# A change to a kernel

A Trainium2 kernel in raw Bass for eight cores. Each change is traced through the code before it is run; then its result is given, and at the end why.

## The inputs

From the reference program:

~~~python
kernel_name = 'mk_adj_seq_d4_adj_128_a8b0b7'
~~~

The reference program's inputs, by name, type and shape, before any split over the cores:

~~~text
x: float32 [8, 2048, 128]
adj: int32 [2048, 2048]
L0_gnn_W: float32 [128, 128]
L0_gnn_a_src: float32 [128]
L0_gnn_a_dst: float32 [128]
L0_gnn_ln_gamma: float32 [128]
L0_gnn_ln_beta: float32 [128]
L1_gnn_Wq: float32 [128, 128]
L1_gnn_Wk: float32 [128, 128]
L1_gnn_Wv: float32 [128, 128]
L1_gnn_Wo: float32 [128, 128]
L1_gnn_bo: float32 [128]
L1_gnn_ln1_g: float32 [128]
L1_gnn_ln1_b: float32 [128]
L1_gnn_W1: float32 [128, 256]
L1_gnn_b1: float32 [256]
L1_gnn_W2: float32 [256, 128]
L1_gnn_b2: float32 [128]
L1_gnn_ln2_g: float32 [128]
L1_gnn_ln2_b: float32 [128]
L2_gnn_Wq: float32 [128, 128]
L2_gnn_Wk: float32 [128, 128]
L2_gnn_Wv: float32 [128, 128]
L2_gnn_Wo: float32 [128, 128]
L2_gnn_bo: float32 [128]
L2_gnn_ln1_g: float32 [128]
L2_gnn_ln1_b: float32 [128]
L2_gnn_W1: float32 [128, 256]
L2_gnn_b1: float32 [256]
L2_gnn_W2: float32 [256, 128]
L2_gnn_b2: float32 [128]
L2_gnn_ln2_g: float32 [128]
L2_gnn_ln2_b: float32 [128]
L3_gnn_W: float32 [128, 128]
L3_gnn_a_src: float32 [128]
L3_gnn_a_dst: float32 [128]
L3_gnn_ln_gamma: float32 [128]
L3_gnn_ln_beta: float32 [128]
~~~

## The kernel

This version passes the check below. Parts that the changes do not touch are left out, as marked.

~~~python
import numpy as np
import concourse.bass as bass
from concourse import mybir
from contextlib import ExitStack
F32 = mybir.dt.float32
I32 = mybir.dt.int32
BF16 = mybir.dt.bfloat16
ONE_HOT = mybir.dt.float8e4
ALU = mybir.AluOpType
ACT = mybir.ActivationFunctionType
AX = mybir.AxisListType
CORES = 8
P = 128
N, D = 2048, 128
RT = N // P
HEADS, HD = 8, 16
FFN = 2 * D
FC = FFN // P
C = 10
EDGES = C * P
NARROW, NARROW_C = 2, 8
CUTS = {10: (0, 4, 7, 10), 9: (0, 3, 6, 9), 8: (0, 3, 6, 8), 7: (0, 3, 5, 7), 6: (0, 2, 4, 6)}
WIDE = 4
FIRST_LOADS, LATER_LOADS = 2 * 3, 2 * 2 + 2 * 14
GS = 2
GROUPS = RT // GS
PER_TILE = len(CUTS[C]) - 1
PER_GROUP = GS * PER_TILE
CHUNKS = RT * PER_TILE
W2 = GS * D
G = GS * HEADS
IDLE_PRODUCTS = 8
RING = 6
BLK = 64
NBLK = N // BLK
COL_OFS, COL_LOC, TABW = NBLK, NBLK + 1, NBLK + 2
BIG = 2.0 ** 100
TINY = 1.0e-30
SLOPE = 0.2
EPS = 1e-5
SCALE = float(HD) ** -0.5
HW = D + 2
VW = D + HEADS
ARENA = 32000
KINDS = ("gat", "tf", "tf", "gat")
def width(t):
    return C if t < RT - NARROW else NARROW_C
def cols_of(t, k):
    return range(*CUTS[width(t)][k:k + 2])
def after(eng, sem, value):
    if value > 0:
        eng.wait_ge(sem, value)
class Semaphores:
    def __init__(self, nc):
        self.nc, self.made, self.phase = nc, {}, 0
    def get(self, name):
        if name not in self.made:
            self.made[name] = self.nc.alloc_semaphore(f"{name}_phase{self.phase}")
        return self.made[name]
    def renew(self):
        if self.made:
            self.nc.clear_and_free_semaphores(list(self.made.values()))
            self.nc.all_engine_barrier()
        self.made, self.phase = {}, self.phase + 1
class Steps:
    def __init__(self, eng, sem):
        self.eng, self.sem, self.n = eng, sem, 0
    def done(self, ins):
        ins.then_inc(self.sem, 1)
        self.n += 1
        return self.n
    def wait(self):
        after(self.eng, self.sem, self.n)
    def then(self, ins):
        self.done(ins)
        self.wait()
def build(nc, a, out, layers=4):
    ctx = ExitStack()
    with ctx:
        def sb(name, shape, dt=F32):
            return ctx.enter_context(nc.sbuf_tensor(name, shape, dt))
        sems = Semaphores(nc)
        sem = sems.get
        starts = nc.dram_tensor("starts", (GROUPS, G, EDGES + 2), BF16).ap()
        kv = {L: nc.dram_tensor(f"kv{L}", (N, 2 * D), F32).ap() for L, kind in enumerate(KINDS) if kind == "tf"}
        ident = sb("ident", [P, P])
        ident_low = sb("ident_low", [P, P], BF16)
        ones = sb("ones", [P, P])
        below = sb("below", [P, P])
        eps_col = sb("eps_col", [P, 1])
        fits = sb("fits", [P, 1], I32)
        x = sb("x", [P, RT, D])
        spread_bits = sb("spread_bits", [P, RT, EDGES], ONE_HOT)
        select_bits = sb("select_bits", [P, RT, C, P], ONE_HOT)
        neighbour = sb("neighbour", [P, RT, C], I32)
        q_parts = sb("q_parts", [P, RT, 3, D], BF16)
        w = {}
        for L, kind in enumerate(KINDS):
            if kind == "tf":
                w[L] = dict(qkv=sb(f"wqkv{L}", [P, 3 * D]), wo=sb(f"wo{L}", [P, D]), w1=sb(f"w1{L}", [P, FFN]),
                            w2=sb(f"w2{L}", [P, FC, D]), b1=sb(f"b1{L}", [P, FC]), rows=sb(f"rows{L}", [1, 2, D]),
                            gb=sb(f"gb{L}", [P, 4, D]))
            else:
                w[L] = dict(w=sb(f"w{L}", [P, HW]), av=sb(f"av{L}", [P, 2]), turned=sb(f"wt{L}", [P, D]),
                            dst=sb(f"dst{L}", [P, P]), gb=sb(f"gb{L}", [P, 2, D]))
        arena = sb("arena", [P, ARENA])
        def carve(*shapes):
            at, views = 0, []
            for shape in shapes:
                size = int(np.prod(shape))
                v = arena[:, at:at + size]
                names = "abcd"[:len(shape)]
                if len(shape) > 1:
                    v = v.rearrange(f"p ({' '.join(names)}) -> p {' '.join(names)}", **dict(zip(names[:-1], shape)))
                views.append(v)
                at += size
            assert at <= ARENA, (at, ARENA)
            return views
        pair = [ctx.enter_context(nc.psum_tensor(f"pair{i}", [P, 1024], F32)) for i in range(2)]
        bank = [pair[i // 2][:, i % 2 * 512:(i % 2 + 1) * 512] for i in range(4)] + [ctx.enter_context(nc.psum_tensor(f"bank{i}", [P, 512], F32))[:] for i in range(4, 8)]
        e = dict(nc=nc, a=a, out=out, sem=sem, kv=kv, ident=ident, ident_low=ident_low, ones=ones, below=below,
                 eps_col=eps_col, fits=fits, x=x, spread_bits=spread_bits, select_bits=select_bits,
                 starts=starts, neighbour=neighbour, q_parts=q_parts, w=w, carve=carve, pair=pair, bank=bank)
        graph_attention(e, 0, True, layers == 1)
        sems.renew()
        for L in (1, 2):
            if L < layers:
                transformer(e, L, layers == L + 1)
                sems.renew()
        if layers == 4:
            graph_attention(e, 3, False, True)
            sems.renew()
    return nc
class Projection:
    def __init__(self, e, L, kind, views, banks, sem):
        self.e, self.kind, self.L, self.banks = e, kind, L, banks
        self.deep = len(banks)
        self.w = e["w"].get(L)
        self.x_turned, self.rest, self.stage, self.h, self.sj = views
        new = lambda name: sem(f"project_{name}")
        self.turned, self.copied, self.product, self.high = new("turned"), new("copied"), new("product"), new("high")
        self.rested, self.middle, self.split, self.staged = new("rested"), new("middle"), new("split"), new("staged")
        self.stored = [new("stored0"), new("stored1")]
    def turn_pe(self, pe, g, x_ready, value):
        if self.kind == "out":
            return
        A = self.banks[g % self.deep][0]
        pe.wait_ge(x_ready, value)
        after(pe, self.staged, g - self.deep + 1)
        after(pe, self.rested, g - self.deep + 1 if self.kind == "tf" else 0)
        for b in range(GS):
            tr = pe.transpose(A[:, b * P:(b + 1) * P], self.e["x"][:, GS * g + b, :], self.e["ident"][:])
        tr.then_inc(self.turned, 1)
    def turn_act(self, act, g):
        if self.kind == "out":
            return
        act.wait_ge(self.turned, g + 1)
        after(act, self.product, g - self.deep + 1)
        act.copy(self.x_turned[g % self.deep], self.banks[g % self.deep][0][:, 0:W2]).then_inc(self.copied, 1)
    def multiply_pe(self, pe, g):
        if self.kind == "out":
            return
        A, Bk = self.banks[g % self.deep]
        x_turned = self.x_turned[g % self.deep]
        pe.wait_ge(self.copied, g + 1)
        if self.kind == "tf":
            for b in range(GS):
                lhs = x_turned[:, b * P:(b + 1) * P]
                pe.matmul(A[:, W2 + b * D:W2 + (b + 1) * D], lhs, self.w["qkv"][:, 0:D], start=True, stop=True)
                mm = pe.matmul(Bk[:, b * 2 * D:(b + 1) * 2 * D], lhs, self.w["qkv"][:, D:3 * D], start=True, stop=True)
        else:
            for b in range(GS):
                pe.matmul(Bk[:, b * HW:(b + 1) * HW], x_turned[:, b * P:(b + 1) * P], self.w["w"][:], start=True, stop=True)
            mm = pe.matmul(A[:, W2:2 * W2], self.w["dst"][:], x_turned, start=True, stop=True)
        mm.then_inc(self.product, 1)
    def evacuate_act(self, act, g):
        if self.kind == "out":
            return
        A, Bk = self.banks[g % self.deep]
        act.wait_ge(self.product, g + 1)
        if self.kind == "tf":
            q = self.e["q_parts"][:, GS * g:GS * g + GS, 0, :]
            act.copy(q, A[:, W2:2 * W2].rearrange("p (b d) -> p b d", b=GS)).then_inc(self.high, 1)
            after(act, self.stored[g % 2], 16 * GS * (g // 2))
            act.copy(self.stage[:, g % 2, :], Bk).then_inc(self.staged, 1)
        else:
            act.copy(self.h[:, GS * g:GS * g + GS, :], Bk[:, 0:GS * HW].rearrange("p (b n) -> p b n", b=GS))
            act.copy(self.sj[:, g * W2:(g + 1) * W2], A[:, W2:2 * W2]).then_inc(self.staged, 1)
    def rest_dve(self, v, g):
        if self.kind != "tf":
            return
        v.wait_ge(self.high, g + 1)
        after(v, self.split, g)
        parts = self.e["q_parts"][:, GS * g:GS * g + GS]
        v.tensor_tensor(self.rest.rearrange("p (b d) -> p b d", b=GS),
                        self.banks[g % self.deep][0][:, W2:2 * W2].rearrange("p (b d) -> p b d", b=GS), parts[:, :, 0, :],
                        ALU.subtract).then_inc(self.rested, 1)
    def middle_act(self, act, g):
        if self.kind != "tf":
            return
        act.wait_ge(self.rested, g + 1)
        act.copy(self.e["q_parts"][:, GS * g:GS * g + GS, 1, :], self.rest.rearrange("p (b d) -> p b d", b=GS)
                 ).then_inc(self.middle, 1)
    def low_dve(self, v, g):
        if self.kind != "tf":
            return
        v.wait_ge(self.middle, g + 1)
        parts = self.e["q_parts"][:, GS * g:GS * g + GS]
        v.tensor_tensor(parts[:, :, 2, :], self.rest.rearrange("p (b d) -> p b d", b=GS), parts[:, :, 1, :],
                        ALU.subtract).then_inc(self.split, 1)
    def store_sp(self, sp, g, x_ready, value):
        if self.kind == "tf":
            sp.wait_ge(self.staged, g + 1)
            for b in range(GS):
                t = GS * g + b
                sp.dma_start(self.e["kv"][self.L][t * P:(t + 1) * P, :], self.stage[:, g % 2, b * 2 * D:(b + 1) * 2 * D]
                             ).then_inc(self.stored[g % 2], 16)
        if self.kind == "out":
            sp.wait_ge(x_ready, value)
            rows = self.e["out"][GS * g * P:GS * (g + 1) * P, :].rearrange("(b p) d -> p b d", p=P)
            sp.dma_start(rows, self.e["x"][:, GS * g:GS * g + GS, :]).then_inc(self.stored[g % 2], 16)
    def all_stored(self, sp):
        if self.kind != "gat":
            for s in range(2):
                sp.wait_ge(self.stored[s], 16 * (GS if self.kind == "tf" else 1) * (GROUPS // 2))
class Norm:
    def __init__(self, e, sem, name, gb, gamma, y, views, rooms=1):
        self.e, self.gamma, self.beta, self.y, self.rooms = e, gb[:, gamma, :], gb[:, gamma + 1, :], y, rooms
        self.normal, self.stats, self.mv, self.sd, self.rs = views
        self.s = {k: sem(f"{name}_{k}") for k in ("added", "counted", "moments", "roots", "inverted", "centred", "out")}
    def moments_dve(self, v, g):
        for b in range(GS):
            ins = v.bn_stats(self.stats[:, b, :], self.y(g, b))
        ins.then_inc(self.s["counted"], 1)
        v.wait_ge(self.s["counted"], g + 1)
        for b in range(GS):
            ins = v.bn_aggr(self.mv[:, GS * (g % self.rooms) + b, :], self.stats[:, b, :])
        ins.then_inc(self.s["moments"], 1)
    def root_act(self, act, g):
        act.wait_ge(self.s["moments"], g + 1)
        act.activation(self.sd, self.mv[:, :, 1], ACT.Sqrt, bias=self.e["eps_col"][:, 0:1]).then_inc(self.s["roots"], 1)
# ... lines 242 to 256 left out
def graph_attention(e, L, first, last):
    nc, a, sem, carve, bank, pair = e["nc"], e["a"], e["sem"], e["carve"], e["bank"], e["pair"]
    ident, ones, x, w = e["ident"], e["ones"], e["x"], e["w"][L]
    follow = "out" if last else "tf"
    SCORES, TURNED, ROOMS = (3, 6, 2) if first else (5, 8, 2)
    TURN = bank[0:3] if first else bank[0:3] + bank[4:7]
    SUMS = bank[3:4] if first else [bank[3], bank[7]]
# ... lines 264 to 279 left out
    LOWERED = 1 + (GROUPS if first else 1)
# ... lines 281 to 283 left out
    def has(k, lag=0):
        return 0 <= k - lag < RT
    def has_group(g):
        return 0 <= g < GROUPS
    LAG = 1 if first else 2
    copied = sem("copied")
    def copy_quarter(act, q):
        act.wait_ge(p_turned, q + 1)
        after(act, gathered, q - TURNED + 1)
        act.copy(turned[:, q % TURNED, :], TURN[q % len(TURN)]).then_inc(copied, 1)
    def load_weights(eng, layers, loaded, parts=(0, 1)):
        def rows(src):
            return src.rearrange("(a n) -> a n", a=1)
        for Lk in layers:
            pre, wk = f"L{Lk}_gnn_", e["w"][Lk]
            if KINDS[Lk] == "gat":
                loads = [(wk["w"][:, 0:D], a[pre + "W"])]
                loads += [(wk["av"][:, k:k + 1], a[pre + m].rearrange("(p a) -> p a", a=1)) for k, m in enumerate(("a_src", "a_dst"))]
                gb = ("ln_gamma", "ln_beta")
            else:
                loads = [(wk["qkv"][:, k * D:(k + 1) * D], a[pre + m]) for k, m in enumerate(("Wq", "Wk", "Wv"))]
                loads += [(wk["wo"][:], a[pre + "Wo"]), (wk["w1"][:], a[pre + "W1"]),
# ... lines 306 to 309 left out
            norms = [(wk["gb"][:, k, :], rows(a[pre + m]).broadcast_to([P, D])) for k, m in enumerate(gb)]
            for dst, src in (loads if 0 in parts else []) + (norms if 1 in parts else []):
                eng.dma_start(dst, src).then_inc(loaded, 16)
    if first:
# ... lines 314 to 336 left out
        QUADS = PER_TILE
        select_turn = lambda t, k: QUADS * (t + max(t - 1, 0) // GS) + k
        start_turn = lambda g, k: QUADS * (min(GS * (g + 1) + 1, RT) + g) + k
    with nc.Block() as block:
        @block.sync
        def _(sp):
            def load(t):
                after(sp, bias_made, t - 1)
                sp.dma_start(adj_rows[:, t % 2, :], adj_tile(t)).then_inc(adj_in[t % 2], 16)
# ... lines 346 to 369 left out
        def _(g):
            if first:
                any_dt = dict(allow_small_or_imprecise_dtypes=True)
                g.memset(ones[:], 1.0)
                g.memset(e["eps_col"][:], EPS)
                g.memset(s["start_row"], 0.0).then_inc(const_made, 1)
                g.wait_ge(const_made, 1)
                g.affine_select(out=ident[:], in_=ones[:], compare_op=ALU.is_equal, fill=0.0, base=0,
                                pattern=[[-1, P]], channel_multiplier=1).then_inc(const_made, 1)
                g.affine_select(out=e["below"][:], in_=ones[:], compare_op=ALU.is_gt, fill=0.0, base=0,
                                pattern=[[1, P]], channel_multiplier=-1)
                g.affine_select(out=s["keep64"].rearrange("p (t b) -> p t b", b=BLK),
                                in_=ones[:, 0:1].broadcast_to([P, C * BLK]).rearrange("p (t b) -> p t b", b=BLK),
                                compare_op=ALU.is_gt, fill=0.0, base=0, pattern=[[0, C], [1, BLK]], channel_multiplier=0)
                g.memset(s["ones_blk"], 1.0)
                g.iota(s["iota2"], pattern=[[2, EDGES]], base=1, channel_multiplier=0, **any_dt)
                g.iota(s["edge_id"], pattern=[[P, C]], base=0, channel_multiplier=1, **any_dt)
                g.iota(tab[:, :, COL_LOC:COL_LOC + 1], pattern=[[0, RT], [0, 1]], base=1, channel_multiplier=1, **any_dt)
                g.wait_ge(const_made, 2)
                g.tensor_copy(e["ident_low"][:], ident[:]).then_inc(const_made, 1)
            def gather_blocks(t):
                g.wait_ge(gidx_made, t + 1)
                after(g, blk_read, t - 2)
                for c in range(width(t)):
                    g.indirect_dma_start(out=s["ablk"][:, t % 3, c, :], out_offset=None, in_=adj_blocks,
                                         in_offset=bass.IndirectOffsetOnAxis(ap=s["gidx"][:, t % 4, c:c + 1], axis=0)
                                         ).then_inc(blk_in[t % 3], 16)
# ... lines 397 to 400 left out
        def _(pe):
            if first:
# ... lines 403 to 409 left out
                for k, Lk in enumerate((0, 3)):
                    mm = pe.matmul(bank[1][:, 2 * k:2 * k + 2], e["w"][Lk]["turned"][:], e["w"][Lk]["av"][:], start=True, stop=True)
                mm.then_inc(wa_made, 1)
                own_turn(1)
# ... lines 414 to 420 left out
            def prefix_sums(t):
                pe.wait_ge(counted, t + 1)
                after(pe, table_made, t)
                after(pe, tab_read, t - 2)
                pe.matmul(bank[5][:, 352:353], e["below"][:], tab[:, t, NBLK - 1:NBLK], start=True, stop=True)
                pe.matmul(bank[5][:, 353:354], ones[:], tab[:, t, NBLK - 1:NBLK], start=True, stop=True).then_inc(prefix, 1)
            def look_up(t):
                pe.wait_ge(onehot_made, t + 1)
                after(pe, tab_read, t)
                pe.wait_ge(table_made, min(t + 3, RT))
                for c in range(width(t)):
                    lhs = spread_bits[:, t, c * P:(c + 1) * P]
                    pe.matmul(bank[5][:, c * TABW:(c + 1) * TABW], lhs, s["hi"][:, t, :], start=True, stop=False)
                    mm = pe.matmul(bank[5][:, c * TABW:(c + 1) * TABW], lhs, s["lo"][:, t, :], start=False, stop=True)
                mm.then_inc(tab_ready, 1)
                for k in range(QUADS):
                    after(pe, turn_read, select_turn(t, k))
                    for c in cols_of(t, k):
                        at = (c - cols_of(t, k)[0]) * P
                        mm = pe.matmul(bank[4][:, at:at + P], spread_bits[:, t, c * P:(c + 1) * P],
                                       e["ident_low"][:], start=True, stop=True)
                    mm.then_inc(turn_full, 1)
            def turn_starts(g):
                pe.wait_ge(flags_made, GS * g + GS)
                for k in range(QUADS):
                    pe.wait_ge(turn_read, start_turn(g, k))
                    for c in cols_of(GS * g, k):
                        at = (c - cols_of(GS * g, k)[0]) * P
                        tr = pe.transpose(bank[4][0:G, at:at + P],
                                          s["flags"][:, g % 2, c].rearrange("p t h -> p (t h)"), ident[:])
                    tr.then_inc(turn_full, 1)
            def turn_probs(t, quarters):
                pe.wait_ge(raised, t + 1)
                for part in quarters:
                    q = 4 * t + part
                    after(pe, copied, q - len(TURN) + 1)
                    for j in range(4):
                        at = (4 * part + j) * P
                        tr = pe.transpose(TURN[q % len(TURN)][:, j * P:(j + 1) * P], score[:, t % SCORES, at:at + P], ident[:])
                    tr.then_inc(p_turned, 1)
            def gather_values(t, quarters):
                after(pe, norm.s["added"], t - len(SUMS) + 1)
                for part in quarters:
                    q = 4 * t + part
                    pe.wait_ge(copied, q + 1)
                    for j in range(4):
                        jt = 4 * part + j
                        mm = pe.matmul(SUMS[t % len(SUMS)][:, 0:D], turned[:, q % TURNED, j * P:(j + 1) * P], h[:, jt, 0:D],
                                       start=(jt == 0), stop=(jt == RT - 1))
                    mm.then_inc(gathered, 1)
# ... lines 471 to 490 left out
        def _(act):
# ... lines 492 to 507 left out
            def far(t):
                act.wait_ge(table_made, t + 1)
                after(act, onehot_made, t)
                edges = width(t) * P
                act.activation(s["far"][:, 0:edges], s["iota2"][:, 0:edges], ACT.Abs, bias=s["minus_sum"][:, t:t + 1]).then_inc(far_made, 1)
            def keep_rows(t):
                act.wait_ge(tab_ready, t + 1)
                after(act, based, t)
                act.copy(s["got"][:, 0:width(t)], bank[5][:, 0:width(t) * TABW].rearrange("p (c n) -> p c n", n=TABW)).then_inc(tab_read, 1)
            def keep_select(t):
                for k in range(QUADS):
                    act.wait_ge(turn_full, select_turn(t, k) + 1)
                    cols = cols_of(t, k)
                    act.copy(select_bits[:, t, cols[0]:cols[-1] + 1, :].rearrange("p c i -> p (c i)"), bank[4][:, 0:len(cols) * P],
                             saturate=False).then_inc(turn_read, 1)
            def keep_starts(g):
                for k in range(QUADS):
                    act.wait_ge(turn_full, start_turn(g, k) + 1)
                    cols = cols_of(GS * g, k)
                    if k == 0:
                        act.wait_ge(const_made, 1)
                        after(act, starts_out[g % 2], 16 * (g // 2))
                    act.activation(s["start_row"][0:G, g % 2, cols[0] * P:(cols[-1] + 1) * P], bank[4][0:G, 0:len(cols) * P], ACT.Copy, scale=-BIG
                                   ).then_inc(turn_read, 1)
            def raise_scores(t):
                act.wait_ge(shifted, t + 1)
                act.activation(score[:, t % SCORES, :], score[:, t % SCORES, :], ACT.Exp, bias=shift[:, t:t + 1],
                               accum_out=den[:, t:t + 1]).then_inc(raised, 1)
            def copy_probs(t):
                for q in range(4 * t, 4 * t + 4):
                    copy_quarter(act, q)
# ... lines 539 to 559 left out
        def _(v):
            ch = Steps(v, chain)
            tally, by_block, by_column = Steps(v, tallied), Steps(v, block_steps), Steps(v, column_steps)
            def make_bias(t):
                v.wait_ge(adj_in[t % 2], 16 * (t // 2 + 1))
                v.tensor_scalar(bias, adj_rows[:, t % 2, :], 0, -BIG, ALU.is_equal, ALU.mult).then_inc(bias_made, 1)
            def lower():
                v.tensor_scalar(si_down, h[:, :, D], SLOPE - 1.0, None, ALU.mult).then_inc(lowered, 1)
            def lower_row():
                parts = GROUPS if first else 1
                for i in range(parts):
                    if first:
                        v.wait_ge(own.staged, i + 1)
                    cols = slice(i * N // parts, (i + 1) * N // parts)
                    v.tensor_scalar(sj_low[:, cols], sj[:, cols], SLOPE, None, ALU.mult).then_inc(lowered, 1)
                lower()
            def slope(t):
                if t == 0:
                    v.wait_ge(lowered, LOWERED)
                after(v, p_turned, 4 * (t - SCORES) + 4)
                v.scalar_tensor_tensor(score[:, t % SCORES, :], sj_low, si_down[:, t:t + 1], sj, ALU.add, ALU.max).then_inc(sloped, 1)
# ... lines 581 to 602 left out
            def running_sums(t):
                if t == 0:
                    v.wait_ge(const_made, 3)
                tally.wait()
                v.tensor_tensor_scan(tab[:, t, 0:NBLK], s["ones_blk"], s["cnt"], 0.0, ALU.mult, ALU.add).then_inc(counted, 1)
            def make_table(t):
                v.wait_ge(prefix, t + 1)
                v.wait_ge(counted, t + 1)
                ch.then(v.tensor_copy(tab[:, t, COL_OFS:COL_OFS + 1], bank[5][:, 352:353]))
                v.tensor_copy(s["total"][:, t:t + 1], bank[5][:, 353:354])
                v.scalar_tensor_tensor(s["minus_sum"][:, t:t + 1], bank[5][:, 352:353], -2.0, tab[:, t, NBLK - 1:NBLK],
                                       ALU.mult, ALU.subtract)
                ch.then(v.tensor_copy(s["hi"][:, t, :], tab[:, t, :]))
                v.tensor_tensor(s["lo"][:, t, :], tab[:, t, :], s["hi"][:, t, :], ALU.subtract).then_inc(table_made, 1)
            def one_hot(t):
                v.wait_ge(far_made, t + 1)
                edges = width(t) * P
                v.tensor_scalar(spread_bits[:, t, 0:edges], s["far"][:, 0:edges], tab[:, t, NBLK - 1:NBLK], None, ALU.is_lt,
                                saturate=False).then_inc(onehot_made, 1)
            def find(t, u):
                for_block, for_column = has(t), has(u)
# ... lines 624 to 657 left out
                if for_block:
                    by_block.wait()
                    v.tensor_reduce(base, part, AX.X, ALU.max).then_inc(based, 1)
                    by_block.done(v.tensor_scalar(blk, blk, float(NBLK - 1), None, ALU.min))
                    after(v, turn_full, start_turn(g - 2, QUADS) if g >= 2 else 0)
                    v.tensor_tensor(s["flags"][:, g % 2, 0:c, b, :], over(starts, HEADS), over(unused, HEADS), ALU.max).then_inc(flags_made, 1)
                if for_column:
# ... lines 665 to 678 left out
                    v.tensor_scalar(neighbour[:, u, 0:cu], col, float(N - 1), None, ALU.min).then_inc(found, 1)
            def add_residual(t):
                v.wait_ge(raised, t + 1)
                ch.then(v.tensor_scalar(inv_den[:, t:t + 1], den[:, t:t + 1], TINY, None, ALU.max))
                ch.then(v.reciprocal(inv_den[:, t:t + 1], inv_den[:, t:t + 1]))
                v.wait_ge(gathered, 4 * t + 4)
                v.scalar_tensor_tensor(x[:, t, :], SUMS[t % len(SUMS)][:, 0:D], inv_den[:, t:t + 1], x[:, t, :], ALU.mult, ALU.add
                                       ).then_inc(norm.s["added"], 1)
            for k in range(RT + 14):
                if has(k, LAG + 2):
                    add_residual(k - LAG - 2)
                if (k - LAG - 3) % 2 == 0 and has_group((k - LAG - 3) // 2):
                    v.wait_ge(norm.s["added"], GS * ((k - LAG - 3) // 2) + GS)
                    norm.moments_dve(v, (k - LAG - 3) // 2)
                if k == 0:
                    lower_row()
                    slope(0)
                if has(k):
                    make_bias(k)
                    top_score(k)
                if first:
                    find(k - 4, k - 7)
                if first and has(k, 1):
                    make_table(k - 1)
                if first and has(k):
                    running_sums(k)
                pairs, late = divmod(k - LAG - 6, 4)
                if late < 2 and has_group(2 * pairs + late):
                    g = 2 * pairs + late
                    norm.apply_dve(v, g, x[:, GS * g:GS * g + GS, :])
                if first and has(k, 2):
                    one_hot(k - 2)
                if k % 2 == 1 and has_group((k - 11) // 2):
                    project.rest_dve(v, (k - 11) // 2)
                if k % 2 == 0 and has_group((k - 12) // 2):
                    project.low_dve(v, (k - 12) // 2)
            if first:
                for tiles in (slice(0, RT - NARROW), slice(RT - NARROW, RT)):
                    ch.then(v.tensor_scalar(s["over"][:, tiles], s["total"][:, tiles], float(width(tiles.start) * P), None, ALU.subtract))
                ch.then(v.tensor_reduce(s["row_over"], s["over"], AX.X, ALU.max))
                ch.then(v.tensor_scalar(e["fits"][:], s["row_over"], 0.0, None, ALU.is_le))
def transformer(e, L, last):
    nc, a, sem, carve, bank, pair = e["nc"], e["a"], e["sem"], e["carve"], e["bank"], e["pair"]
    ident, ones, x, w = e["ident"], e["ones"], e["x"], e["w"][L]
    q_parts, kv = e["q_parts"], e["kv"][L]
    follow = "out" if last else KINDS[L + 1]
    (h, sj, kv_ring, weighted, prod, score, turned, row_max, start_row, prob, select, o, den, o_turned, y1, normal, x1,
     x1_turned, hidden, y2, stats, mv, sd, rs, x_turned) = carve(
        (RT, HW), (N,), (RING, C, 2 * D), (4, WIDE, VW), (2, WIDE, D), (2, C, GS, HEADS), (EDGES,), (EDGES,),
        (2, EDGES // 2 + 1), (2, C, G), (2, WIDE, P), (2, GS, D), (GS, HEADS), (W2,), (W2,), (W2,), (W2,), (W2,), (FC, W2),
        (W2,), (GS, 6), (GS, 2), (GS,), (GS,), (W2,))
    stage, rest = carve((2, 4 * D), (W2,))
    start_row = start_row.bitcast(BF16)
    project_views = ([x_turned], rest, stage, h, sj)
    project = Projection(e, L + 1, follow, project_views, [(bank[2], bank[3])], sem)
    project_dense = Projection(e, L + 1, follow, project_views, [(bank[6], bank[7])], sem)
    tile_of = lambda y: lambda g, b: y[:, b * D:(b + 1) * D]
    norm1 = Norm(e, sem, "norm1", w["gb"], 0, tile_of(y1), (normal, stats, mv, sd, rs))
    norm2 = Norm(e, sem, "norm2", w["gb"], 2, tile_of(y2), (normal, stats, mv, sd, rs))
    A, Bk = bank[6], bank[7]
    SUMS = bank[5]
    kv_in = [[sem(f"kv_in{r}_{k}") for k in range(PER_TILE)] for r in range(RING)]
    start_in = [sem("start_in0"), sem("start_in1")]
    spread, prod_made, score_made, tp_full, tp_read = sem("spread"), sem("prod_made"), sem("score_made"), sem("tp_full"), sem("tp_read")
    scans, maxima_full, shifted, raised, den_put, widened, weighed, summed = (sem("scans"), sem("maxima_full"), sem("shifted"), sem("raised"), sem("den_put"),
                                                                sem("widened"), sem("weighed"), sem("summed"))
    den_steps, o_ready = sem("den_steps"), sem("o_ready")
    o_tr, o_copied, y1_prod, x1_tr, x1_copied, h_prod, h_relu, y2_prod = (
        sem(n) for n in ("o_tr", "o_copied", "y1_prod", "x1_tr", "x1_copied", "h_prod", "h_relu", "y2_prod"))
    TURNS = PER_TILE
    TURN = (bank[4], bank[2], bank[3])
    MAXIMA = bank[4][:, 0:C * G]
    def chunk_cols(t, k):
        cuts = CUTS[width(t)]
        return slice(cuts[k], cuts[k + 1])
    def edges_in(t, k):
        return 16 * sum(chunk_cols(u, k).stop - chunk_cols(u, k).start for u in range(t % RING, t + 1, RING))
    def chunk(n):
        t, k = divmod(n, PER_TILE)
        return t, t // GS, t % GS, chunk_cols(t, k)
    def chunks_of(g, part, parts):
        size = PER_GROUP // parts
        return range(PER_GROUP * g + size * part, PER_GROUP * g + size * part + size)
    class Tail:
        @staticmethod
        def turn_o_pe(pe, g):
            pe.wait_ge(o_ready, GS * g + GS)
            after(pe, norm2.s["added"], g)
            for b in range(GS):
                tr = pe.transpose(A[:, b * P:(b + 1) * P], o[:, g % 2, b, :], ident[:])
            tr.then_inc(o_tr, 1)
        @staticmethod
        def project_o_pe(pe, g):
            pe.wait_ge(o_copied, g + 1)
            for b in range(GS):
                pe.matmul(Bk[:, b * D:(b + 1) * D], o_turned[:, b * P:(b + 1) * P], w["wo"][:], start=True, stop=False)
                mm = pe.matmul(Bk[:, b * D:(b + 1) * D], ones[0:1, :], w["rows"][0:1, 0, :], start=False, stop=True)
            mm.then_inc(y1_prod, 1)
        @staticmethod
        def turn_x1_pe(pe, g):
            pe.wait_ge(norm1.s["out"], g + 1)
            for b in range(GS):
                tr = pe.transpose(A[:, b * P:(b + 1) * P], x1[:, b * D:(b + 1) * D], ident[:])
            tr.then_inc(x1_tr, 1)
        @staticmethod
        def hidden_pe(pe, g):
            pe.wait_ge(x1_copied, g + 1)
            for c in range(FC):
                mm = pe.matmul(Bk[:, c * W2:(c + 1) * W2], w["w1"][:, c * P:(c + 1) * P], x1_turned, start=True, stop=True)
            mm.then_inc(h_prod, 1)
        @staticmethod
        def feed_back_pe(pe, g):
            pe.wait_ge(h_relu, FC * g + FC)
            for b in range(GS):
                at = A[:, W2 + b * D:W2 + (b + 1) * D]
                for c in range(FC):
                    pe.matmul(at, hidden[:, c, b * P:(b + 1) * P], w["w2"][:, c, :], start=(c == 0), stop=False)
                mm = pe.matmul(at, ones[0:1, :], w["rows"][0:1, 1, :], start=False, stop=True)
            mm.then_inc(y2_prod, 1)
        @staticmethod
        def copy_o_act(act, g):
            act.wait_ge(o_tr, g + 1)
            after(act, y1_prod, g)
            act.copy(o_turned, A[:, 0:W2]).then_inc(o_copied, 1)
        @staticmethod
        def copy_x1_act(act, g):
            act.wait_ge(x1_tr, g + 1)
            after(act, h_prod, g)
            act.copy(x1_turned, A[:, 0:W2]).then_inc(x1_copied, 1)
        @staticmethod
        def hidden_act(act, g):
            after(act, y2_prod, g)
            for c in range(FC):
                act.wait_ge(h_prod, g + 1)
                act.activation(hidden[:, c, :], Bk[:, c * W2:(c + 1) * W2], ACT.Relu, bias=w["b1"][:, c:c + 1]).then_inc(h_relu, 1)
        @staticmethod
        def first_sum_dve(v, g):
            v.wait_ge(y1_prod, g + 1)
            v.tensor_tensor(y1.rearrange("p (b d) -> p b d", b=GS), Bk[:, 0:W2].rearrange("p (b d) -> p b d", b=GS),
                            x[:, GS * g:GS * g + GS, :], ALU.add).then_inc(norm1.s["added"], 1)
            v.wait_ge(norm1.s["added"], g + 1)
            norm1.moments_dve(v, g)
        @staticmethod
        def first_norm_dve(v, g):
            norm1.apply_dve(v, g, x1.rearrange("p (b d) -> p b d", b=GS))
        @staticmethod
        def second_sum_dve(v, g):
            v.wait_ge(y2_prod, g + 1)
            v.wait_ge(norm1.s["out"], g + 1)
            v.tensor_tensor(y2, A[:, W2:2 * W2], x1, ALU.add).then_inc(norm2.s["added"], 1)
            v.wait_ge(norm2.s["added"], g + 1)
            norm2.moments_dve(v, g)
        @staticmethod
        def second_norm_dve(v, g):
            norm2.apply_dve(v, g, x[:, GS * g:GS * g + GS, :])
    STEPS = PER_GROUP * (GROUPS - 1) + 27
    def due(n, lag):
        g, late = divmod(n - lag, PER_GROUP)
        return [g] if late == 0 and 0 <= g < GROUPS else []
    def edges_gpsimd(pool):
        for t in range(RT):
            r = t % RING
            after(pool, weighed, PER_TILE * (t - RING + 1))
            for k in range(PER_TILE):
                for c in range(C)[chunk_cols(t, k)]:
                    pool.indirect_dma_start(out=kv_ring[:, r, c, :], out_offset=None, in_=kv,
                                            in_offset=bass.IndirectOffsetOnAxis(ap=e["neighbour"][:, t, c:c + 1], axis=0)
                                            ).then_inc(kv_in[r][k], 16)
    def edges_sync(sp):
        for n in range(STEPS):
            for g in due(n, 0):
                after(sp, scans, 2 * (g - 2) + 2)
                sp.dma_start(start_row[0:G, g % 2, :], e["starts"][g]).then_inc(start_in[g % 2], 16)
            for g in due(n, 20):
                project.store_sp(sp, g, norm2.s["out"], g + 1)
        project.all_stored(sp)
    def edges_tensor(pe):
        def spread_queries(n):
            t, _, _, cols = chunk(n)
            after(pe, prod_made, n - 1)
            for i, c in enumerate(range(C)[cols]):
                for part in range(3):
                    mm = pe.matmul(bank[n % 2][:, i * D:(i + 1) * D], e["spread_bits"][:, t, c * P:(c + 1) * P],
                                   q_parts[:, t, part, :], start=(part == 0), stop=(part == 2))
            mm.then_inc(spread, 1)
        def turn_scores(g):
            pe.wait_ge(score_made, PER_GROUP * (g + 1))
            after(pe, shifted, g)
            after(pe, tp_read, TURNS * g)
            after(pe, project.staged, g - 2 if follow != "out" else 0)
            after(pe, project.rested, g - 2 if follow == "tf" else 0)
            for k in range(TURNS):
                for c in cols_of(GS * g, k):
                    at = (c - cols_of(GS * g, k)[0]) * P
                    tr = pe.transpose(TURN[k][0:G, at:at + P],
                                      score[:, g % 2, c].rearrange("p t h -> p (t h)"), ident[:])
                tr.then_inc(tp_full, 1)
        def turn_maxima(g):
            pe.wait_ge(scans, 2 * g + 2)
            for c in range(width(GS * g)):
                tr = pe.transpose(MAXIMA[:, c * G:(c + 1) * G], row_max[0:G, c * P:(c + 1) * P], ident[0:G, 0:G])
            tr.then_inc(maxima_full, 1)
        def sum_values(n):
            t, g, b, cols = chunk(n)
            pe.wait_ge(weighed, n + 1)
            pe.wait_ge(den_put, n + 1)
            pe.wait_ge(widened, n + 1)
            after(pe, o_ready, GS * g)
            at = SUMS[:, b * VW:(b + 1) * VW]
            for i, c in enumerate(range(C)[cols]):
                mm = pe.matmul(at, select[:, n % 2, i, :], weighted[:, n % 4, i, :], start=(c == 0), stop=(c == width(t) - 1))
            mm.then_inc(summed, 1)
        def keep_warm(n):
            if n >= CHUNKS:
                pe.wait_ge(prod_made, CHUNKS)
                for _ in range(IDLE_PRODUCTS):
                    pe.matmul(bank[0][:, 0:P], e["ident_low"][:], e["ident_low"][:], start=True, stop=True)
        def sum_part(g, part):
            for n in chunks_of(g, part, 3):
                sum_values(n)
        for n in range(STEPS):
            if n < CHUNKS:
                spread_queries(n)
            for g in due(n, 12):
                keep_warm(n)
                Tail.turn_o_pe(pe, g)
            for g in due(n, 7):
                keep_warm(n)
                turn_maxima(g)
            for g in due(n, 9):
                keep_warm(n)
                sum_part(g, 0)
            for g in due(n, 12):
                keep_warm(n)
                Tail.project_o_pe(pe, g)
            for g in due(n, 16):
                keep_warm(n)
                Tail.hidden_pe(pe, g)
            for g in due(n, 19):
                keep_warm(n)
                project.multiply_pe(pe, g)
            for g in due(n, 10):
                sum_part(g, 1)
            for g in due(n, 11):
                sum_part(g, 2)
            for g in due(n, 15):
                keep_warm(n)
                Tail.turn_x1_pe(pe, g)
            for g in due(n, 16):
                keep_warm(n)
                Tail.feed_back_pe(pe, g)
            for g in due(n, 5):
                keep_warm(n)
                turn_scores(g)
            for g in due(n, 18):
                keep_warm(n)
                pe.wait_ge(tp_read, TURNS * min(g + 3, GROUPS))
                project.turn_pe(pe, g, norm2.s["out"], g + 1)
    def edges_scalar(act):
        def copy_scores(g):
            after(act, scans, 2 * g)
            for k in range(TURNS):
                act.wait_ge(tp_full, TURNS * g + k + 1)
                cols = cols_of(GS * g, k)
                act.copy(turned[0:G, cols[0] * P:(cols[-1] + 1) * P], TURN[k][0:G, 0:len(cols) * P]).then_inc(tp_read, 1)
        def raise_scores(g):
            act.wait_ge(shifted, g + 1)
            at = prob[:, g % 2, 0:width(GS * g)].rearrange("p c g -> p (c g)")
            act.activation(at, at, ACT.Exp, scale=SCALE).then_inc(raised, 1)
            act.wait_ge(raised, g + 1)
        def prepare_sum(n):
            t, g, b, cols = chunk(n)
            many = cols.stop - cols.start
            after(act, summed, n - 1)
            act.copy(select[:, n % 2, 0:many], e["select_bits"][:, t, cols, :]).then_inc(widened, 1)
            act.copy(weighted[:, n % 4, 0:many, D:VW], prob[:, g % 2, cols, b * HEADS:(b + 1) * HEADS]).then_inc(den_put, 1)
        def prepare_part(g, part):
            for n in chunks_of(g, part, 3):
                prepare_sum(n)
        for n in range(STEPS):
            for g in due(n, 6):
                copy_scores(g)
            for g in due(n, 8):
                prepare_part(g, 0)
            for g in due(n, 26):
                project.middle_act(act, g)
            for g in due(n, 14):
                Tail.copy_x1_act(act, g)
            for g in due(n, 7):
                raise_scores(g)
            for g in due(n, 11):
                prepare_part(g, 2)
            for g in due(n, 12):
                Tail.copy_o_act(act, g)
            for g in due(n, 18):
                project.turn_act(act, g)
            for g in due(n, 8):
                prepare_part(g, 1)
            for g in due(n, 13):
                norm1.root_act(act, g)
            for g in due(n, 17):
                norm2.root_act(act, g)
            for g in due(n, 22):
                project.evacuate_act(act, g)
            for g in due(n, 14):
                Tail.hidden_act(act, g)
    def edges_vector(v):
        def score_edges(n):
            t, g, b, cols = chunk(n)
            many = cols.stop - cols.start
            r = t % RING
            v.wait_ge(kv_in[r][n % PER_TILE], edges_in(t, n % PER_TILE))
            v.wait_ge(spread, n + 1)
            after(v, score_made, n - 1)
            v.tensor_tensor(prod[:, n % 2, 0:many], bank[n % 2][:, 0:many * D].rearrange("p (c d) -> p c d", c=many),
                            kv_ring[:, r, cols, 0:D], ALU.mult).then_inc(prod_made, 1)
            v.wait_ge(prod_made, n + 1)
            if n % PER_GROUP == 0:
                after(v, shifted, g - 1)
            v.tensor_reduce(score[:, g % 2, cols, b, :], prod[:, n % 2, 0:many].rearrange("p c (h w) -> p c h w", w=HD), AX.X,
                            ALU.add).then_inc(score_made, 1)
        def sweep(g):
            v.wait_ge(tp_read, TURNS * (g + 1))
            v.wait_ge(start_in[g % 2], 16 * (g // 2 + 1))
            after(v, maxima_full, g)
            edges = width(GS * g) * P
            v.tensor_tensor_scan(row_max[0:G, 0:edges], start_row[0:G, g % 2, 0:edges], turned[0:G, 0:edges], -BIG, ALU.add, ALU.max
                                 ).then_inc(scans, 1)
            v.wait_ge(scans, 2 * g + 1)
            back = row_max[0:G, 0:edges][:, ::-1]
            v.tensor_tensor_scan(back, start_row[0:G, g % 2, 1:edges + 1][:, ::-1], back, -BIG, ALU.add, ALU.max).then_inc(scans, 1)
        def shift(g):
            v.wait_ge(maxima_full, g + 1)
            after(v, den_put, PER_GROUP * (g - 1))
            c = width(GS * g)
            v.tensor_tensor(prob[:, g % 2, 0:c].rearrange("p c g -> p (c g)"), score[:, g % 2, 0:c].rearrange("p c t h -> p (c t h)"),
                            MAXIMA[:, 0:c * G], ALU.subtract).then_inc(shifted, 1)
        def weigh(n):
            t, g, b, cols = chunk(n)
            many = cols.stop - cols.start
            v.wait_ge(raised, g + 1)
            after(v, summed, n - 3)
            v.tensor_tensor(weighted[:, n % 4, 0:many, 0:D].rearrange("p c (h w) -> p c h w", w=HD),
                            kv_ring[:, t % RING, cols, D:2 * D].rearrange("p c (h w) -> p c h w", w=HD),
                            prob[:, g % 2, cols, b * HEADS:(b + 1) * HEADS].rearrange("p c (h a) -> p c h a", a=1
                                                                                       ).broadcast_to([P, many, HEADS, HD]),
                            ALU.mult).then_inc(weighed, 1)
        def divide(g):
            at = SUMS[:, 0:GS * VW].rearrange("p (b n) -> p b n", b=GS)
            v.wait_ge(summed, PER_GROUP * (g + 1))
            v.tensor_scalar(den, at[:, :, D:VW], TINY, None, ALU.max).then_inc(den_steps, 1)
            v.wait_ge(den_steps, 2 * g + 1)
            v.reciprocal(den, den).then_inc(den_steps, 1)
            v.wait_ge(den_steps, 2 * g + 2)
            for b in range(GS):
                v.tensor_tensor(o[:, g % 2, b, :].rearrange("p (h w) -> p h w", w=HD),
                                at[:, b, 0:D].rearrange("p (h w) -> p h w", w=HD),
                                den[:, b, :].rearrange("p (h a) -> p h a", a=1).broadcast_to([P, HEADS, HD]), ALU.mult
                                ).then_inc(o_ready, 1)
        def weigh_part(g, part):
            for n in chunks_of(g, part, 3):
                weigh(n)
        for n in range(STEPS):
            if n < CHUNKS:
                score_edges(n)
            for g in due(n, 9):
                weigh_part(g, 2)
            for g in due(n, 16):
                Tail.second_sum_dve(v, g)
            for g in due(n, 7):
                weigh_part(g, 0)
            for g in due(n, 6):
                shift(g)
            for g in due(n, 11):
                divide(g)
            for g in due(n, 21):
                project.rest_dve(v, g)
            for g in due(n, 13):
                Tail.first_norm_dve(v, g)
            for g in due(n, 17):
                Tail.second_norm_dve(v, g)
            for g in due(n, 5):
                sweep(g)
            for g in due(n, 12):
                Tail.first_sum_dve(v, g)
            for g in due(n, 8):
                weigh_part(g, 1)
            for g in due(n, 26):
                project.low_dve(v, g)
    (_, _, keys_values, k_turned, adj_rows, bias, masked, weights_turned, q_tile, q_heads, head_mask, top, top_shift,
     total) = carve((RT, HW), (N,), (RT, 2 * D), (N,), (N,), (N // 2,), (N,), (N,), (D,), (HEADS, P), (HEADS,), (1,), (1,), (1,))
    adj_rows, bias = adj_rows.bitcast(I32), bias.bitcast(BF16)
    mask_made, table_in, rows_in = sem("d_mask_made"), sem("d_table_in"), sem("d_rows_in")
    k_tr, k_copied, q_steps, q_tr, q_masked, bias_made = (sem(n) for n in ("d_k_tr", "d_k_copied", "d_q_steps", "d_q_tr",
                                                                          "d_q_masked", "d_bias_made"))
    scored, masked_made, topped, top_shifted, d_raised, p_tr, p_copied, d_summed, d_steps, head_made = (
        sem(n) for n in ("d_scored", "d_masked", "d_topped", "d_shifted", "d_raised", "d_p_tr", "d_p_copied", "d_summed",
                         "d_steps", "d_head_made"))
    def dense_gpsimd(pool):
        pool.affine_select(out=head_mask, in_=ones[:, 0:HEADS], compare_op=ALU.is_ge, fill=0.0, base=0,
                           pattern=[[-HD, HEADS]], channel_multiplier=1).then_inc(mask_made, 1)
        pool.wait_ge(mask_made, 1)
        pool.affine_select(out=head_mask, in_=head_mask, compare_op=ALU.is_ge, fill=0.0, base=HD - 1,
                           pattern=[[HD, HEADS]], channel_multiplier=-1).then_inc(mask_made, 1)
    def dense_sync(sp):
        sp.dma_start(keys_values, kv.rearrange("(k p) n -> p k n", p=P)).then_inc(table_in, 16)
        for t in range(RT):
            after(sp, bias_made, t)
            sp.dma_start(adj_rows, a["adj"][t * P:(t + 1) * P, :]).then_inc(rows_in, 16)
            if t % GS == GS - 1:
                project_dense.store_sp(sp, t // GS, norm2.s["out"], t // GS + 1)
        project_dense.all_stored(sp)
    def dense_tensor(pe):
# ... lines 1092 to 1096 left out
        for t in range(RT):
# ... lines 1098 to 1100 left out
            for hd in range(HEADS):
                m = HEADS * t + hd
                after(pe, p_copied, 2 * m)
                for k in range(4):
                    mm = pe.matmul(bank[k], q_heads[:, hd, :], k_turned[:, k * 512:(k + 1) * 512], start=True, stop=True)
                mm.then_inc(scored, 1)
                pe.wait_ge(d_raised, m + 1)
# ... lines 1108 to 1116 left out
            if t % GS == GS - 1:
                g = t // GS
                after(pe, project_dense.staged, g if follow != "out" else 0)
                after(pe, project_dense.rested, g if follow == "tf" else 0)
                Tail.turn_o_pe(pe, g)
                Tail.project_o_pe(pe, g)
# ... lines 1123 to 1193 left out
    def either(eng, edges, dense):
        fit = eng.value_load(e["fits"][0:1, 0:1], min_val=0, max_val=1)
        with eng.If(fit == 1):
            edges(eng)
        with eng.Else():
            dense(eng)
    with nc.Block() as block:
        @block.gpsimd
        def _(pool):
            either(pool, edges_gpsimd, dense_gpsimd)
        @block.sync
        def _(sp):
            either(sp, edges_sync, dense_sync)
        @block.tensor
        def _(pe):
            either(pe, edges_tensor, dense_tensor)
        @block.scalar
        def _(act):
            either(act, edges_scalar, dense_scalar)
        @block.vector
        def _(v):
            either(v, edges_vector, dense_vector)
NAMES = ['x', 'adj'] + [f'L{L}_gnn_{n}' for L in (0, 3) for n in ('W', 'a_src', 'a_dst', 'ln_gamma', 'ln_beta')] + \
        [f'L{L}_gnn_{n}' for L in (1, 2) for n in ('Wq', 'Wk', 'Wv', 'Wo', 'bo', 'ln1_g', 'ln1_b', 'W1', 'b1', 'W2', 'b2',
                                                   'ln2_g', 'ln2_b')]
def node_order():
    weights = (1.0 + np.arange(N)) ** -0.5
    weights *= N / 256 / weights.mean()
    tiles, load = [[] for _ in range(RT)], [float(P * (C - width(t))) for t in range(RT)]
    for node in range(N):
        t = min((t for t in range(RT) if len(tiles[t]) < P), key=lambda t: load[t])
        tiles[t].append(node)
        load[t] += weights[node]
    return [node for tile in tiles for node in tile]
LAYERS = 4
def kernel(**inputs):
# ... lines 1230 to 1236 left out
    cores = [{**shared, 'x': np.ascontiguousarray(batch[c][order])} for c in range(CORES)]
    nc = bacc.Bacc("TRN2", target_bir_lowering=False, num_devices=CORES)
    args = {name: nc.dram_tensor(f"in_{name}", v.shape, mybir.dt.from_np(v.dtype), kind="ExternalInput").ap()
            for name, v in cores[0].items()}
    out = nc.dram_tensor("result", (N, D), F32, kind="ExternalOutput").ap()
# ... lines 1242 to 1246 left out
~~~

## The check

Each version is built for the chip and then run in the instruction-level simulator with its race detector on. The run must end, and the outputs must be finite and agree with the reference within bounds. A version can fail by a data race, a semaphore race, a deadlock, NaN or inf, wrong values, a read of memory that it has not written, or a refusal by the build. The simulator fills memory that was never written with NaN and refuses most reads of bytes that still belong to an earlier tile.

## Change 1, to the kernel above

~~~diff
--- before.py
+++ after.py
@@ -30,6 +30,7 @@
 W2 = GS * D
 G = GS * HEADS
 IDLE_PRODUCTS = 8
+FIRST_FILL, FILL = 24, 8
 RING = 6
 BLK = 64
 NBLK = N // BLK
@@ -856,6 +857,8 @@
         def spread_queries(n):
             t, _, _, cols = chunk(n)
             after(pe, prod_made, n - 1)
+            for _ in range(FIRST_FILL if n < 2 * PER_GROUP else FILL):
+                pe.matmul(bank[n % 2][:, 0:P], e["ident_low"][:], e["ident_low"][:], start=True, stop=True)
             for i, c in enumerate(range(C)[cols]):
                 for part in range(3):
                     mm = pe.matmul(bank[n % 2][:, i * D:(i + 1) * D], e["spread_bits"][:, t, c * P:(c + 1) * P],
~~~

### Trace

1. Hunk by hunk. Hunk 1 adds `FIRST_FILL, FILL = 24, 8` at module level. Hunk 2, in `spread_queries`, adds 24 or 8 matmuls per chunk after the wait on `prod_made` and before the query products. Each writes `bank[n % 2][:, 0:P]` (banks 0 and 1) and reads `e["ident_low"]` as both operands. No semaphore, pool tag or tile is added.

2. Names. Can `FIRST_FILL` or `FILL` collide? The printed constants have `FIRST_LOADS` and `LATER_LOADS`, and `affine_select` takes a lower-case keyword `fill=`. The only uses of the new names are in the new loop header, so hunk 1 alters nothing else.

3. Operand legality. `ident_low = sb("ident_low", [P, P], BF16)` is in SBUF, [128, 128], used as stationary and moving. The output is 128 fp32 columns, 512 bytes, inside one 2 KiB bank. The Trainium skill's PSUM page lets TensorE write fp32 to PSUM and limits one matmul to one bank; both hold. The operands have equal partition counts of 128.

4. Who writes `ident_low` before its first read? In layer 0, `g.tensor_copy(e["ident_low"][:], ident[:]).then_inc(const_made, 1)` runs on gpsimd. Layer 1 begins after that Block and after `sems.renew()`, which calls `all_engine_barrier()`. Inside layer 0, `make_table` and the tally path wait on `const_made` too (`running_sums` waits for 3), so the copy has ended well before. It lies outside `arena`, so no carve overlays it. The values are finite zeros and ones.

5. Does a filler overwrite a bank Vector still reads? The wait is `after(pe, prod_made, n - 1)` and it precedes the loop. Vector increments `prod_made` once per chunk on the `tensor_tensor` that reads `bank[n % 2]`.
   n=0: value -1, no wait; bank 0 has no reader yet in this block.
   n=1: value 0, no wait; bank 1 likewise.
   n=2: waits for 1, so chunk 0's read of bank 0 has completed.
   n=23: waits for 22, so chunks 0 to 21 are read; chunk 21 was the last in bank 1, and chunk 22 is in bank 0.
   n=47, the last (CHUNKS = 16·3 = 48): waits for 46, covering chunk 45 in bank 1.
   The reader possibly still active is chunk n-1, in the other bank. The increment is on the reading instruction itself, so it fires on completion.

6. Does any other engine touch banks 0 or 1 in the edge path? `TURN = (bank[4], bank[2], bank[3])`, `MAXIMA` is in bank 4, `SUMS = bank[5]`, `A, Bk = bank[6], bank[7]`, and `project` takes banks 2 and 3. Only `score_edges` reads banks 0 and 1. Readers from the layer before are behind the Block's end and the barrier in `renew`, which closes the unwaited n=0 and n=1.

7. Does filler data leak into the query sums? For i=0, part 0 has `start=(part == 0)`, which clears the bank's bits and overwrites columns 0:128. Parts 1 and 2 add to that. For i=1 to 3, each part 0 starts its own columns and its group ends before the next opens. The fillers all come before i=0, so no open group's bits are cleared between its parts. The Trainium skill's tensor-engine page states that matmuls start and complete in program order, so filler writes land before the real ones; only LDWEIGHTS are pulled ahead.

8. Can Vector read too early? It waits `spread >= n + 1`, and `mm.then_inc(spread, 1)` binds to the last real product, since `mm` is assigned only in the real loop and the fillers drop their results. The order in step 7 makes that increment follow all fillers. No count changes, so `spread` still reaches 48.

9. Counts and progress. `PER_GROUP` = 2·3 = 6, so n = 0 to 11 take 24 fillers each (288) and n = 12 to 47 take 8 each (288): 576 small matmuls per transformer layer. None of them waits, so no cycle can form; they only delay PE. Neighbours on PE: after the loop, the real products of the same chunk; before it, the previous step's work, in other banks.

10. The idle fill: `keep_warm` writes bank 0 only when `n >= CHUNKS`, after `prod_made` reaches 48, and no `spread_queries` runs then. The dense path does not call `spread_queries`, so its omitted lines do not decide anything.

11. Weighing. No fault was found. The riskiest access is the first filler of chunk n into the bank that chunk n-2 filled; `after(pe, prod_made, n - 1)` placed before it closes that, and `start=(part == 0)` discards the filler values. The forecast is that the version passes.

Verdict before the run: it passes the check (chance of passing: 96 in 100).

### Result

The version passed the check. It also gave the right result on a Trainium2 chip.

## Why change 1 passed

A near version failed with a data race:

~~~text
PsumBankConflict: PSUM bank conflict (core 0): PE WRITE(bank5) and the earlier DVE READ(bank5) both use PSUM bank 5, partitions 0-31, and nothing orders them: the earlier instruction is DVE instruction #775 and engine PE is only synchronized with DVE instructions through #774.
[cut]
~~~

From that version to this one:

~~~diff
--- before.py
+++ after.py
@@ -31,5 +31,5 @@
 G = GS * HEADS
 IDLE_PRODUCTS = 8
-FIRST_FILL, FILL = 24, 6
+FIRST_FILL, FILL = 24, 8
 RING = 6
 BLK = 64
@@ -858,4 +858,6 @@
             t, _, _, cols = chunk(n)
             after(pe, prod_made, n - 1)
+            for _ in range(FIRST_FILL if n < 2 * PER_GROUP else FILL):
+                pe.matmul(bank[n % 2][:, 0:P], e["ident_low"][:], e["ident_low"][:], start=True, stop=True)
             for i, c in enumerate(range(C)[cols]):
                 for part in range(3):
@@ -898,11 +900,7 @@
             for n in chunks_of(g, part, 3):
                 sum_values(n)
-        def fill(n):
-            for _ in range(FIRST_FILL if n < 2 * PER_GROUP else FILL):
-                pe.matmul(SUMS[:, 3 * P:4 * P], e["ident_low"][:], e["ident_low"][:], start=False, stop=True, skip_group_check=True)
         for n in range(STEPS):
             if n < CHUNKS:
                 spread_queries(n)
-                fill(n)
             for g in due(n, 12):
                 keep_warm(n)
~~~

The riskiest point is a filler writing a bank that Vector has not finished reading. Fillers go to `bank[n % 2]`, the bank that chunk n-2 used, and `after(pe, prod_made, n - 1)` stands before the loop. Its count includes chunk n-2's `tensor_tensor`, which reads that bank and increments `prod_made` itself. The first real product, with `start=(part == 0)`, then discards the filler values in columns 0 to 127, and `spread` is incremented after them in PE program order.

The near version wrote its fillers into `SUMS[:, 3 * P:4 * P]`, which is bank 5, with no wait of their own. `divide` reads columns 0 to 271 of that bank. The message names bank 5 and a DVE read; in the edge path the only Vector instructions that read bank 5 are `divide`'s. At n=12 `fill` came right after `spread_queries(12)`, which waits for `prod_made` 11, up to chunk 10. The latest Vector work that PE had waited for was chunk 11's `tensor_reduce`, through `score_made` 12 in `turn_scores(1)` at n=11, and `divide(0)` follows that reduce on Vector. The wait on `o_ready` in `turn_o_pe` came only after the fill.

Columns 384 to 511 are disjoint from 0 to 271, yet the PSUM page's rule is by bank and quadrant, not by address, and the message applies it. In the edge path the passing version writes bank 5 only in `sum_values`, behind `after(pe, o_ready, GS * g)`.

The trace in hindsight. The forecast was right, and step 5 decided it, with step 6 excluding other users of banks 0 and 1. One detail is false: step 4 says "`make_table` and the tally path wait on `const_made` too"; `make_table` waits on `prefix`, `counted` and its own chain, and the printed wait for 3 is in `running_sums`. The conclusion of step 4 still holds through that wait and the barrier in `renew`. Recounted and correct: the waits 22 at n=23 and 46 at n=47, 48 chunks, 288 plus 288 fillers. The simulator pass agrees with step 6 on the unwaited n=0 and n=1; the chip run gave the right result too. The dense path's left-out lines did not decide the case.

To carry over. When dummy matmuls are added to keep TensorE busy, find every other engine's reads and writes of the whole target PSUM bank, not only of the columns written, and check that a wait or a draining barrier placed before the dummies covers each engine's latest of those accesses.
